# A change to a kernel

A Trainium2 kernel in raw Bass. Each change is traced through the code before it is run; then its result is given, and at the end why.

## The inputs

From the reference program:

~~~python
kernel_name = 'mk_cond_resid_d1_seqx_r4_ac04f9'
~~~

The reference program's inputs, by name, type and shape:

~~~text
x: float32 [32, 64, 1024]
cond_512: float32 [32, 128]
L0_cond_weights: float32 [4, 64, 64, 3]
L0_cond_biases: float32 [4, 64]
L0_cond_mod_w: float32 [4, 64, 128]
L0_cond_mod_b: float32 [4, 64]
~~~

## The kernel

This version passes the check below. Parts that the changes do not touch are left out, as marked.

~~~python
from contextlib import ExitStack
import concourse.bass as bass
from concourse import mybir
F32 = mybir.dt.float32
ACT = mybir.ActivationFunctionType
ALU = mybir.AluOpType
AX_X = mybir.AxisListType.X
P = 128
BLUR = (1, 3, 3, 1)
BLURS = (1, 6, 15, 20, 15, 6, 1)
V_A0, V_B0, V_E1, V_E2, V_D3, V_SB1, V_SB2, V_SQ1, NVEC = range(9)
W_S0, W_E1, W_ID, W_E2, W_A0, W_D3, W_C, NPV = range(8)
B_T, B_S, B_U, B_SS, NB = 0, 9, 13, 17, 19
def modulated_conv_kernel(nc, x, cond, weights, biases, mod_w, mod_b, out):
    B, C, L = x.shape
    LAYERS, _, _, K = weights.shape
    STYLE = cond.shape[1]
    QUADS = B // 4
    SCALE2 = 1.0 / (C * K * K)
    SCALE = float(SCALE2 ** 0.5)
    EPS = 1e-8
    BP = B + 2
    NR, NF, NH, NT = 5, 9, 7, 9
    EDGE = 4
    WXE, WX0, WY, WZ = EDGE + 5, EDGE + 3, EDGE + 2, EDGE + 1
    PADL = 4
    XW = L + 16
    ND, NI, NQ = 518, 258, 256
    LATE = 2
    NX, NO_T, NW = 4, 4, 2
    ctx = ExitStack()
    with ctx:
        def sb(name, shape, dt=F32):
            return ctx.enter_context(nc.sbuf_tensor(name, shape, dt))
        def ps(name, shape):
            return ctx.enter_context(nc.psum_tensor(name, shape, F32))
        def sem(name):
            return ctx.enter_context(nc.semaphore(name))
        def bufs(make, name, n, *a):
            return [make(f"{name}{s}", *a) for s in range(n)]
        ident = sb("ident", [P, P])
        ident2 = sb("ident2", [P, C])
        wn = sb("wn", [C, LAYERS, C, K])
        mwn = sb("mwn", [P, 2, STYLE])
        cn = sb("cn", [B, STYLE])
        bn = sb("bn", [2 * LAYERS, C])
        biases2 = sb("biases2", [P, 2, LAYERS])
        mbias, bias = biases2[:, 0], biases2[:, 1]
        mwT = sb("mwT", [P, LAYERS, C])
        cT = sb("cT", [P, B])
        style = sb("style", [P, LAYERS, B])
        style2 = sb("style2", [C, LAYERS, B])
        wsq = sb("wsq", [C, LAYERS, C, K])
        wsum = sb("wsum", [C, LAYERS, C])
        wsumT = sb("wsumT", [C, LAYERS, C])
# ... lines 56 to 59 left out
        dm = sb("dm", [P, LAYERS, B])
        vec = sb("vec", [P, NVEC, BP])
        pvec = sb("pvec", [P, NPV, B // 2])
        cid2 = sb("cid2", [C, 12, C])
        cid1 = sb("cid1", [C, 8, C])
        F_st = sb("F_st", [P, NF, C])
        V_st = sb("V_st", [P, K, C])
        W0_st = sb("W0_st", [P, K, C])
        G_mv = sb("G_mv", [P, K, C])
        w0T = sb("w0T", [C, K, C])
        w2T = sb("w2T", [C, K, C])
        sqrt_warm = sb("sqrt_warm", [P, 1])
        pe_warm = sb("pe_warm", [P, 256])
        y_st = sb("y_st", [P, 6, C])
        z_st = sb("z_st", [P, 3, P])
        o_st = sb("o_st", [P, 3, C])
        xe = sb("xe", [C, 2, B, WXE])
        xse = sb("xse", [C, 2, B, WXE])
        x0e = sb("x0e", [P, 2, B, WX0 + 1])
        ye = sb("ye", [P, 2, B, WY + 1])
        ze = sb("ze", [P, 2, B, WZ + 1])
        yc = sb("yc", [P, B])
        zc = sb("zc", [P, B])
        oe = sb("oe", [C, B, 2, EDGE])
# ... lines 84 to 97 left out
        ot = bufs(sb, "ot", NO_T, [P, 2, L])
        p_c = bufs(ps, "p_c", 2, [P, 2, 512])
        p_k = ps("p_k", [P, 2, 512])
        p_h = ps("p_h", [P, 2, 512])
        p_x, p_y = p_c
        padded = sem("padded")
        warm_made = sem("warm_made")
        zeroed = sem("zeroed")
        ident_made = sem("ident_made")
        ident2_made = sem("ident2_made")
        w_loaded = sem("w_loaded")
        mw_loaded = sem("mw_loaded")
        cond_loaded = sem("cond_loaded")
        b_loaded = sem("b_loaded")
        e_loaded = sem("e_loaded")
        x_loaded = bufs(sem, "x_loaded", NX)
        put = {n: sem(f"put_{n}") for n in ("styleT", "bias", "w2T", "wsumT", "style", "demod",
                                            "GT", "FT", "oT", "yst", "x0e", "ye", "ze", "oe", "yc", "zc", "oc")}
        copied = {n: sem(f"copied_{n}") for n in ("styleT", "wsumT", "w0T", "G_mv", "V_st", "W0_st", "F_st", "w2T", "o_st", "y_st")}
        made = {n: sem(f"made_{n}") for n in ("cid", "bias", "wsum", "style2", "s0", "dt", "e2", "e1", "a0", "vec",
                                              "z_st", "zc", "xse", "x0e", "ye", "ze", "yc", "c", "oe", "oep", "e_read",
                                              "id", "d3")}
        dve_step = sem("dve_step")
        act_step = sem("act_step")
        sqrt_done = sem("sqrt_done")
        A_made = sem("A_made")
# ... lines 124 to 131 left out
        T_sums = sem("T_sums")
        d_made = sem("d_made")
        dd_made = sem("dd_made")
        dx_made = sem("dx_made")
# ... lines 136 to 144 left out
        y02_made = sem("y02_made")
        y13_made = sem("y13_made")
        edge_put = sem("edge_put")
        edge_added = sem("edge_added")
        stored = bufs(sem, "stored", NO_T)
        def wait(eng, s, value):
            if value > 0:
                eng.wait_ge(s, value)
        def view(a, offset, dims):
            return bass.AP(a.tensor, a.offset + offset, [list(a.ap[0])] + [list(n) for n in dims])
        def col(v, n):
            return vec[:, v, n:n + 1]
        def pcol(v, n):
            return pvec[:, v, n:n + 1]
        def bank_bc1(q):
            return p_c[(q + 1) % 2] if q + 1 < QUADS else p_k
        def bank_bc3(q):
            return p_c[q % 2] if q + 1 < QUADS else p_h
        def add_ident(eng, q):
            wait(eng, T_ident, q)
            eng.tensor_tensor(di_sb[:], ident2[:].unsqueeze(1).to_broadcast([P, 2, C]),
                              pvec[:, W_ID, 2 * q:2 * q + 2].unsqueeze(2).to_broadcast([P, 2, C]), ALU.mult)\
                .then_inc(di_made, 1)
            eng.wait_ge(T_evac, 4 * (q + 1))
            eng.wait_ge(di_made, q + 1)
            w = Tw[q % NW][:, 4]
            eng.tensor_tensor(w, w, di_sb[:], ALU.add).then_inc(T_ident, 1)
        def sum_blocks(eng, q):
            w = Tw[q % NW]
            eng.wait_ge(T_ident, q + 1)
            eng.tensor_tensor(w[:, B_S:B_S + 4], w[:, 8:0:-2], w[:, 7:0:-2], ALU.add).then_inc(T_sums, 1)
            blk = 2 * C
            a = w[:]
            eng.tensor_tensor(w[:, B_U:B_U + 4].rearrange("p (a b) j c -> p a b (j c)", b=2),
                              view(a, 8 * blk, ((-4 * blk, 2), (-blk, 2), (1, blk))),
                              view(a, 6 * blk, ((-4 * blk, 2), (-blk, 2), (1, blk))), ALU.add).then_inc(T_sums, 1)
            eng.wait_ge(T_sums, 3 * q + 1)
            eng.tensor_tensor(w[:, B_SS:B_SS + 2], w[:, B_S:B_S + 4:2], w[:, B_S + 1:B_S + 4:2], ALU.add).then_inc(T_sums, 1)
        def make_dx(eng, q):
            eng.wait_ge(padded, NX)
            eng.wait_ge(x_loaded[q % NX], 32 * (q // NX + 1))
            wait(eng, bc2_done, q - 1)
            a = xin[q % NX][:]
            eng.tensor_tensor(dx_sb[q % 2][:], view(a, 1, ((XW, 2), (4, 2), (4, NI))),
                              view(a, 3, ((XW, 2), (0, 2), (4, NI))), ALU.subtract).then_inc(dx_made, 1)
        block = ctx.enter_context(nc.Block())
        @block.gpsimd
        def _(pool):
            pool.memset(ident[:], 0.0).then_inc(zeroed, 1)
            pool.wait_ge(zeroed, 1)
            pool.affine_select(out=ident[:], in_=ident[:], compare_op=ALU.not_equal, fill=1.0, base=0,
                               pattern=[[-1, P]], channel_multiplier=1).then_inc(ident_made, 1)
            for t in (z_st, xe, x0e, ye, ze, y_st):
                pool.memset(t[:], 0.0).then_inc(zeroed, 1)
            pool.wait_ge(ident_made, 1)
            pool.tensor_tensor(ident2[:], ident[:, 0:C], ident[:, C:P], ALU.add).then_inc(ident2_made, 1)
            pool.wait_ge(ident2_made, 1)
            pool.wait_ge(made["a0"], 2)
            make_dx(pool, 0)
            pool.wait_ge(dx_made, 1)
            pool.wait_ge(copied["w2T"], 1)
            for dst, k in ((z_st[C:P, 0, 0:C], 0), (z_st[0:C, 1, 0:C], 1), (z_st[0:C, 1, C:P], 0),
                           (z_st[C:P, 1, 0:C], 2), (z_st[C:P, 1, C:P], 1), (z_st[0:C, 2, C:P], 2)):
                pool.tensor_copy(dst, w2T[:, k]).then_inc(made["z_st"], 1)
            pool.wait_ge(made["z_st"], 6)
            pool.wait_ge(made["style2"], 1)
            pool.wait_ge(e_loaded, 32)
            for side in range(2):
                pool.tensor_tensor(xse[:, side], xe[:, side],
                                   style[0:C, 0, :].unsqueeze(2).to_broadcast([C, B, WXE]), ALU.mult)\
                    .then_inc(made["xse"], 1)
            n_edge = [0]
            def edge_step(ins):
                n_edge[0] += 1
                ins.then_inc(edge_added, 1)
                pool.wait_ge(edge_added, n_edge[0])
            def add_offset(dst, v, width):
                rows = dst.shape[0]
                for side in range(2):
                    d = dst[:, side, :, 1 - side:1 - side + width]
                    edge_step(pool.tensor_tensor(d, d, vec[0:rows, v, 0:B].unsqueeze(2).to_broadcast([rows, B, width]),
                                                 ALU.add))
            def finish_x0():
                pool.wait_ge(made["e_read"], 2)
                add_offset(x0e[0:C], V_B0, WX0)
                pool.tensor_copy(x0e[C:P, :, :, 0:WX0], x0e[0:C, :, :, 1:WX0 + 1]).then_inc(made["x0e"], 1)
                pool.wait_ge(made["x0e"], 1)
            def finish_y():
                pool.wait_ge(made["e_read"], 4)
                add_offset(ye[:], V_SB1, WY)
                for rows, side, n in ((slice(0, C), 0, 1), (slice(C, P), 1, WY - 1)):
                    pool.tensor_tensor(ye[rows, side, :, n], ye[rows, side, :, n], vec[rows, V_SQ1, 0:B], ALU.add)\
                        .then_inc(made["ye"], 1)
                    pool.wait_ge(made["ye"], 2 if side else 1)
            def finish_z():
                pool.wait_ge(made["e_read"], 6)
                add_offset(ze[:], V_SB2, WZ)
                edge_step(pool.tensor_tensor(xe[:], xe[:], bias[0:C, 3:4].unsqueeze(1).unsqueeze(1)
                                             .to_broadcast([C, 2, B, WXE]), ALU.add))
# ... lines 244 to 253 left out
            def put_edges(q):
                pool.wait_ge(made["oep"], 2)
                wait(pool, stored[q % NO_T], 32 * (q // NO_T))
                ends = view(ot[q % NO_T][:], 0, ((L, 2), (L - EDGE, 2), (1, EDGE)))
                pool.tensor_copy(ends, oep[:, 2 * q:2 * q + 2]).then_inc(edge_put, 1)
# ... lines 259 to 276 left out
        def _(sp):
            sp.dma_start(mwn[:], mod_w.rearrange("(t l) c s -> (l c) t s", t=2)).then_inc(mw_loaded, 16)
            sp.dma_start(wn[:], weights.rearrange("l o i k -> o l i k")).then_inc(w_loaded, 16)
            def load(q, j):
                wait(sp, x3_made, q - NX + 1)
                wait(sp, d_made, q - NX + 1)
                wait(sp, dx_made, q - NX + 1)
                b = 4 * q + 2 * j
                sp.dma_start(xin[q % NX][:, j, PADL:PADL + L], x[b:b + 2].rearrange("a c l -> (a c) l"))\
                    .then_inc(x_loaded[q % NX], 16)
            def store(q, j):
                sp.wait_ge(y02_made, 2 * q + 2)
                sp.wait_ge(y13_made, 2 * q + 2)
                sp.wait_ge(edge_put, q + 1)
                b = 4 * q + 2 * j
                sp.dma_start(out[b:b + 2].rearrange("i c l -> c i l"), ot[q % NO_T][j * C:(j + 1) * C])\
                    .then_inc(stored[q % NO_T], 16)
            def store_sample(q, i, j):
                sp.wait_ge(y02_made, 2 * q + i + 1)
                sp.wait_ge(y13_made, 2 * q + i + 1)
                sp.wait_ge(edge_put, q + 1)
                sp.dma_start(out[4 * q + 2 * j + i], ot[q % NO_T][j * C:(j + 1) * C, i]).then_inc(stored[q % NO_T], 16)
            for q in range(2):
                for j in range(2):
                    load(q, j)
            sp.wait_ge(zeroed, 3)
            sp.dma_start(xe[:, 0, :, 1:WXE], x[:, :, 0:WXE - 1].rearrange("b c n -> c b n")).then_inc(e_loaded, 16)
            sp.dma_start(xe[:, 1, :, 0:WXE - 1], x[:, :, L - WXE + 1:L].rearrange("b c n -> c b n")).then_inc(e_loaded, 16)
            for j in range(2):
                load(2, j)
            for q in range(QUADS):
                if q + 3 < QUADS:
                    sp.wait_ge(a2_done, q + 1)
                    for j in range(2):
                        load(q + 3, j)
                for r in (range(LATE + 1) if q == LATE else range(q, q + 1) if LATE < q < QUADS - 1 else ()):
                    for j in range(2):
                        store(r, j)
            for i in range(2):
                for j in range(2):
                    store_sample(QUADS - 1, i, j)
            for s in range(NO_T):
                n = len(range(s, QUADS, NO_T))
                sp.wait_ge(stored[s], 32 * n + (32 if s == (QUADS - 1) % NO_T else 0))
        @block.tensor
        def _(pe):
            def transposed(l, bank, c0):
                for k in range(K):
                    ins = pe.matmul(bank[0:C, c0 + k * C:c0 + (k + 1) * C], wn[:, l, :, k], ident[0:C, 0:C],
                                    start=True, stop=True)
                return ins
            def blurred_taps(l, bank, cid, n, par, k):
                for h in range(2):
                    b0 = 2 + par - k
                    ins = pe.matmul(bank[h * C:(h + 1) * C, 0:n * C], wn[:, l, :, k],
                                    cid[:, b0:b0 + 2 * n - 1:2, :], start=(k == 0), stop=(k == K - 1),
                                    skip_group_check=True)
                return ins
            def blurred_halves(l, bank, cid, n):
                for k in range(K):
                    for h in range(2):
                        b0 = 2 + h - k
                        ins = pe.matmul(bank[h * C:(h + 1) * C, 0:n * C], wn[:, l, :, k],
                                        cid[:, b0:b0 + 2 * n - 1:2, :], start=(k == 0), stop=(k == K - 1),
                                        skip_group_check=True)
                return ins
# ... lines 343 to 353 left out
            for h in range(2):
                ins = pe.matmul(p_h[h * C:(h + 1) * C, 1, 0:2 * LAYERS], bn[:], ident[0:2 * LAYERS, 0:2 * LAYERS],
                                start=True, stop=True)
            ins.then_inc(put["bias"], 1)
            pe.wait_ge(w_loaded, 16)
            pe.wait_ge(made["cid"], 1)
            blurred_taps(1, p_h[:, 0], cid2, 5, 0, 0)
            pe.wait_ge(copied["styleT"], 1)
            for l in range(LAYERS):
                ins = pe.matmul(p_x[0:C, 1, l * B:(l + 1) * B], mwT[:, l], cT[:], start=True, stop=True)
            ins.then_inc(put["style"], 1)
            def sums_turned(half):
                pe.wait_ge(made["wsum"], 2 - half)
                for l in (2 * half, 2 * half + 1):
                    ins = pe.transpose(p_k[0:C, half, l * C:(l + 1) * C], wsum[:, l, :], ident[0:C, 0:C])
                ins.then_inc(put["wsumT"], 1)
            sums_turned(1)
            sums_turned(0)
            blurred_taps(1, p_h[:, 0], cid2, 5, 0, 1)
            for half in (1, 0):
                pe.wait_ge(copied["wsumT"], 2 - half)
                pe.wait_ge(made["style2"], 1)
                for l in (2 * half, 2 * half + 1):
                    ins = pe.matmul(p_k[0:C, half, 256 + l * B:256 + (l + 1) * B], wsumT[:, l], style2[:, l, :],
                                    start=True, stop=True)
                ins.then_inc(put["demod"], 1)
            for a in range(K):
                for h in range(2):
                    ins = pe.matmul(p_y[h * C:(h + 1) * C, 1, a * C:(a + 1) * C], wn[:, 3, :, K - 1 - a], ident[0:C, 0:C],
                                    start=True, stop=True)
            ins.then_inc(put["GT"], 1)
            blurred_taps(1, p_h[:, 0], cid2, 5, 0, 2).then_inc(put["FT"], 1)
            for k in range(K):
                ins = blurred_taps(1, p_x[:, 0], cid2, 4, 1, k)
            ins.then_inc(put["FT"], 1)
            transposed(0, p_y[:, 0], 0)
            transposed(2, p_y[:, 0], 256).then_inc(put["w2T"], 1)
            pe.wait_ge(made["dt"], 4)
            for j in range(len(BLUR)):
                ins = pe.matmul(p_x[0:C, 1, j * C:(j + K) * C], cid1[:, 2 + j], wn[:, 1].rearrange("o i k -> o k i"),
                                start=(j == 0), stop=(j == len(BLUR) - 1), skip_group_check=True)
            ins.then_inc(put["yst"], 1)
            def compose_R(q, bank):
                pe.wait_ge(A_made, 2 * (q + 1))
                if q > 1:
                    pe.wait_ge(T_evac, 4 * q)
                for b in range(K):
                    for i in range(2):
                        for j in range(2):
                            rows = slice(j * C, (j + 1) * C)
                            ins = pe.matmul(bank[i * C:(i + 1) * C, j, b * C:(b + K) * C], V_st[rows, K - 1 - b, :],
                                            A_sb[q % 2][rows, i], start=(b == 0), stop=(b == K - 1),
                                            skip_group_check=True)
                ins.then_inc(R_done, 1)
            def compose_H(q):
                pe.wait_ge(R_evac, 2 * (q + 1))
                if q > 0:
                    pe.wait_ge(T_evac, 4 * q - 2)
                for f in range(NF):
                    par = f % 2
                    n = 3 - par
                    to = (f + par) // 2
                    for i in range(2):
                        rows = slice(i * C, (i + 1) * C)
                        for j in range(2):
                            ins = pe.matmul(p_k[j * C:(j + 1) * C, i, to * C:(to + n) * C], F_st[rows, f, :],
                                            R_sb[q % 2][rows, j, par::2], start=(f == 0), stop=(f == NF - 1),
                                            skip_group_check=True)
                ins.then_inc(H_done, 1)
            def compose_T(q):
                pe.wait_ge(H_evac, 2 * (q + 1))
                wait(pe, T_evac, 4 * q)
                if q == 0:
                    pe.wait_ge(copied["W0_st"], 2)
                    pe.wait_ge(R_evac, 4)
                if 2 <= q <= 3:
                    pe.wait_ge(made["e_read"], 2 * (q + 1))
                for k, first, n in ((2, 0, NH), (1, 1, NH), (0, 2, NH - 1)):
                    for i in range(2):
                        for j in range(2):
                            rows = slice(j * C, (j + 1) * C)
                            pe.matmul(p_h[i * C:(i + 1) * C, j, first * C:(first + n) * C], W0_st[rows, k, :],
                                      H_sb[rows, i, 0:n], start=(k == 2), stop=(k == 0), skip_group_check=True)
                for i in range(2):
                    for j in range(2):
                        rows = slice(j * C, (j + 1) * C)
                        ins = pe.matmul(p_k[i * C:(i + 1) * C, j, NH * C:(NH + 1) * C], W0_st[rows, 0, :],
                                        H_sb[rows, i, NH - 1], start=True, stop=True, skip_group_check=True)
                ins.then_inc(T_done, 1)
            def part(q, bank, blocks, moving):
                for n, blk in enumerate(blocks):
                    for i in range(2):
                        rows = slice(i * C, (i + 1) * C)
                        for j in range(2):
                            ins = pe.matmul(bank[j * C:(j + 1) * C, i], Tw[q % NW][rows, blk, j, :],
                                            moving(rows, j, n), start=(n == 0), stop=(n == len(blocks) - 1),
                                            skip_group_check=True)
                return ins
            def parity(bank, h):
                return bank[:, :, h::2]
            def half(bank, h):
                return bank[:, :, h * NQ:(h + 1) * NQ]
            def product_a2(q):
                bank = p_c[q % 2]
                pe.wait_ge(T_sums, 3 * (q + 1))
                wait(pe, y02_made, 2 * q)
                pe.wait_ge(x3_made, q + 1)
                part(q, bank[:, :, 0:NQ], (B_SS, B_SS + 1, 0), lambda rows, j, n: x3[rows, j, n:n + NQ]).then_inc(a2_done, 1)
            def product_bc2(q):
                bank = p_c[(q + 1) % 2]
                pe.wait_ge(dx_made, q + 1)
                wait(pe, y13_made, 2 * q)
                a = dx_sb[q % 2]
                part(q, parity(bank, 0), (B_S, B_S + 2, 0), lambda rows, j, n: a[rows, j, 0, n:n + NQ])
                part(q, parity(bank, 1), (B_S + 1, B_S + 3), lambda rows, j, n: a[rows, j, 1, n:n + NQ]).then_inc(bc2_done, 1)
            def product_a13(q):
                bank = p_c[q % 2]
                pe.wait_ge(d_made, q + 1)
                pe.wait_ge(t_made, 2 * (q + 1))
                def odd(of):
                    return lambda rows, j, n: d_sb[q % 2][rows, j, of, 1 + 2 * n:1 + 2 * n + 2 * NQ - 1:2]
                part(q, half(bank, 0), (B_U, B_U + 2, 0), odd(0))
                part(q, half(bank, 1), (B_U + 1, B_U + 3), odd(1)).then_inc(a13_done, 1)
            def product_bc1(q):
                bank = bank_bc1(q)
                pe.wait_ge(dd_made, q + 1)
                if q + 1 < QUADS:
                    pe.wait_ge(s_made, 2 * (q + 1))
                part(q, parity(bank, 0), (8, 4, 0), lambda rows, j, n: dd_sb[rows, j, 0, 0, n:n + NQ])
                part(q, parity(bank, 1), (6, 2), lambda rows, j, n: dd_sb[rows, j, 0, 1, n:n + NQ]).then_inc(bc1_done, 1)
            def product_bc3(q):
                bank = bank_bc3(q)
                if q + 1 < QUADS:
                    pe.wait_ge(e_made, 4 * (q + 1))
                part(q, parity(bank, 0), (7, 3), lambda rows, j, n: dd_sb[rows, j, 1, 0, n:n + NQ])
                part(q, parity(bank, 1), (5, 1), lambda rows, j, n: dd_sb[rows, j, 1, 1, n:n + NQ]).then_inc(bc3_done, 1)
            p_e = p_h[:, 0]
            def edge_x0():
                pe.wait_ge(made["xse"], 2)
                pe.wait_ge(copied["w0T"], 1)
                for k in range(K):
                    for side in range(2):
                        ins = pe.matmul(p_y[side * C:(side + 1) * C, 0, 0:B * WX0], w0T[:, k, :],
                                        xse[:, side, :, k:k + WX0], start=(k == 0), stop=(k == K - 1),
                                        skip_group_check=True)
                ins.then_inc(put["x0e"], 1)
            def edge_y():
                pe.wait_ge(made["x0e"], 1)
                pe.wait_ge(copied["y_st"], 2)
                pe.wait_ge(T_evac, 8)
                for k, rows in ((0, P), (2, C)):
                    c = 4 - 2 * k
                    ins = pe.matmul(p_e[:, 0:2 * B * WY], y_st[0:rows, c:c + 2, :].rearrange("p a c -> p (a c)"),
                                    x0e[0:rows, :, :, k:k + WY], start=(k == 0), stop=(k == 2))
                ins.then_inc(put["ye"], 1)
            def edge_z():
                pe.wait_ge(made["ye"], 2)
                for k in range(3):
                    ins = pe.matmul(p_e[:, 0:2 * B * WZ], z_st[:, k, :], ye[:, :, :, k:k + WZ],
                                    start=(k == 0), stop=(k == 2))
                ins.then_inc(put["ze"], 1)
# ... lines 515 to 525 left out
            compose_R(0, p_k)
            pe.wait_ge(copied["F_st"], 2)
            pe.wait_ge(made["bias"], 1)
            compose_R(1, p_h)
            pe.wait_ge(made["vec"], 1)
            for k in range(K):
                ins = pe.matmul(p_x[0:C, 0, 0:B], wn[:, 1, :, k], vec[0:C, V_B0, 0:B], start=(k == 0),
                                stop=(k == K - 1))
            ins.then_inc(put["yc"], 1)
            compose_H(0)
            pe.wait_ge(copied["G_mv"], 1)
            blurred_halves(3, p_y[:, 1], cid1, 3).then_inc(put["oT"], 1)
            compose_T(0)
            pe.wait_ge(made["z_st"], 6)
            pe.wait_ge(made["yc"], 1)
            pe.wait_ge(copied["y_st"], 2)
            for k in range(3):
                ins = pe.matmul(p_x[:, 1, 0:B], z_st[:, k, :], yc[:], start=(k == 0), stop=(k == 2))
            ins.then_inc(put["zc"], 1)
            compose_H(1)
            edge_x0()
            pe.wait_ge(made["zc"], 1)
            pe.wait_ge(copied["o_st"], 1)
            for k in range(3):
# ... lines 550 to 575 left out
        def _(act):
            def copy(o, a, signal=act_step, scale=1.0):
                act.activation(o, a, ACT.Copy, scale=scale).then_inc(signal, 1)
            act.dma_start(cn[:], cond).then_inc(cond_loaded, 16)
            act.dma_start(bn[0:LAYERS], mod_b).then_inc(b_loaded, 16)
            act.dma_start(bn[LAYERS:2 * LAYERS], biases).then_inc(b_loaded, 16)
            act.wait_ge(padded, 1)
            act.activation(sqrt_warm[:], xin[0][:, 0, 0:1], ACT.Sqrt)
            def copy_taps(l, to, name):
                for h in range(2):
                    copy(to[h * C:(h + 1) * C], wn[:, l].rearrange("o i k -> o k i"), copied[name])
            act.wait_ge(w_loaded, 16)
            copy_taps(2, V_st, "V_st")
# ... lines 589 to 591 left out
            for n, half in enumerate((1, 0)):
                of = slice(2 * half, 2 * half + 2)
                act.wait_ge(put["wsumT"], n + 1)
                copy(wsumT[:, of], p_k[0:C, half, 2 * half * C:2 * (half + 1) * C].rearrange("p (l c) -> p l c", c=C),
                     copied["wsumT"])
            act.wait_ge(put["GT"], 1)
            copy(G_mv[:], p_y[:, 1, 0:K * C].rearrange("p (a c) -> p a c", c=C), copied["G_mv"])
            act.wait_ge(put["FT"], 1)
            copy(F_st[:, 0:NF:2], p_h[:, 0, 0:5 * C].rearrange("p (a c) -> p a c", c=C), copied["F_st"], 1.0 / 32)
            for n, half in enumerate((1, 0)):
                of = slice(2 * half, 2 * half + 2)
                act.wait_ge(made["dt"], 2 * (n + 1))
                act.activation(dq[:, of], dt_[:, of], ACT.Sqrt).then_inc(sqrt_done, 1)
            def make_A(q):
                wait(act, R_done, q - 1)
                for i in range(2):
                    act.activation(A_sb[q % 2][:, i], G_mv[:], ACT.Copy, scale=pcol(W_E2, 2 * q + i)).then_inc(A_made, 1)
            def evac_R(q, bank):
                act.wait_ge(R_done, q + 1)
                wait(act, H_done, q - 1)
                for j in range(2):
                    act.activation(R_sb[q % 2][:, j], bank[:, j, 0:NR * C].rearrange("p (a c) -> p a c", c=C), ACT.Copy,
                                   scale=pcol(W_E1, 2 * q + j)).then_inc(R_evac, 1)
            def evac_H(q):
                act.wait_ge(H_done, q + 1)
                wait(act, T_done, q)
                for i in range(2):
                    act.activation(H_sb[:, i], p_k[:, i, 0:NH * C].rearrange("p (a c) -> p a c", c=C), ACT.Copy,
                                   scale=pcol(W_A0, 2 * q + i)).then_inc(H_evac, 1)
# ... lines 621 to 629 left out
            def make_x3(q):
                act.wait_ge(padded, NX)
                act.wait_ge(x_loaded[q % NX], 32 * (q // NX + 1))
                wait(act, a2_done, q)
                act.activation(x3[:], view(xin[q % NX][:], 3, ((XW, 2), (4, NI))), ACT.Copy).then_inc(x3_made, 1)
            def evac_t(q):
                act.wait_ge(a2_done, q + 1)
                wait(act, s_made, 2 * (q - 1))
                for i in range(2):
                    act.activation(t_sb[q % 2][:, i], p_c[q % 2][:, i, 0:NQ], ACT.Identity, bias=pcol(W_C, 2 * q + i),
                                   scale=pcol(W_D3, 2 * q + i)).then_inc(t_made, 1)
            act.wait_ge(put["FT"], 2)
            copy(F_st[:, 1:NF:2], p_x[:, 0, 0:4 * C].rearrange("p (a c) -> p a c", c=C), copied["F_st"], 1.0 / 32)
            act.wait_ge(put["w2T"], 1)
            copy(w2T[:], p_y[0:C, 0, 256:256 + 3 * C].rearrange("p (k c) -> p k c", c=C), copied["w2T"])
            act.wait_ge(made["e2"], 2)
            act.wait_ge(copied["G_mv"], 1)
            make_A(0)
            make_A(1)
            act.wait_ge(put["yst"], 1)
            act.wait_ge(zeroed, 7)
            copy(y_st[0:C], p_x[0:C, 1, 0:6 * C].rearrange("p (a c) -> p a c", c=C), copied["y_st"], 0.25)
            copy(y_st[C:P, 4:6], p_x[0:C, 1, 2 * C:4 * C].rearrange("p (a c) -> p a c", c=C), copied["y_st"], 0.25)
            act.wait_ge(made["e1"], 2)
            evac_R(0, p_k)
            copy(w0T[:], p_y[0:C, 0, 0:3 * C].rearrange("p (k c) -> p k c", c=C), copied["w0T"])
            evac_R(1, p_h)
            copy_taps(0, W0_st, "W0_st")
            act.wait_ge(made["a0"], 2)
            evac_H(0)
            act.wait_ge(put["oT"], 1)
            copy(o_st[:], p_y[:, 1, 0:3 * C].rearrange("p (a c) -> p a c", c=C), copied["o_st"], 0.125)
            make_x3(0)
# ... lines 663 to 675 left out
                    evac_R(q + 2, p_k)
                if q + 3 < QUADS:
                    make_A(q + 3)
        @block.vector
        def _(dve):
            n_step = [0]
            n_made = {}
# ... lines 683 to 692 left out
            def then():
                dve.wait_ge(*last[0])
            def tt(o, a, b, op, name=None):
                step(dve.tensor_tensor(o, a, b, op), name)
            def ts(o, a, s1, s2=None, op0=ALU.mult, op1=ALU.bypass, name=None):
                if s2 is None:
                    step(dve.tensor_scalar(o, a, s1, None, op0), name)
                else:
                    step(dve.tensor_scalar(o, a, s1, s2, op0, op1), name)
            def stt(o, a, s1, b, op0, op1, name=None):
                step(dve.scalar_tensor_tensor(out=o, in0=a, scalar=s1, in1=b, op0=op0, op1=op1), name)
            dve.memset(pe_warm[:], 0.0).then_inc(warm_made, 1)
            for b in range(NX):
                dve.memset(xin[b][:, :, 0:PADL], 0.0)
                dve.memset(xin[b][:, :, PADL + L:XW], 0.0).then_inc(padded, 1)
            dve.memset(vec[:], 0.0).then_inc(padded, 1)
            for t in (cid2, cid1):
                dve.memset(t[:], 0.0).then_inc(padded, 1)
            dve.wait_ge(ident_made, 1)
            dve.wait_ge(padded, NX + 3)
            for cid, coefs in ((cid2, BLURS), (cid1, BLUR)):
                for j, v in enumerate(coefs):
                    ts(cid[:, 2 + j], ident[0:C, 0:C], float(v),
                       name="cid" if cid is cid1 and j == len(coefs) - 1 else None)
            dve.wait_ge(w_loaded, 16)
            for of in (slice(2, 4), slice(0, 2)):
                tt(wsq[:, of], wn[:, of], wn[:, of], ALU.mult)
                then()
                step(dve.tensor_reduce(wsum[:, of], wsq[:, of], AX_X, ALU.add), "wsum")
# ... lines 722 to 725 left out
            def gi(a, h):
                return a[:, h::2]
            def gj(a, h):
                return a.rearrange("p (q j i) -> p q j i", j=2, i=2)[:, :, h]
            def pgi(v, h):
                return pvec[halves[h], v]
            def pgj(v, h):
                return pvec[halves[h], v].rearrange("p (q i) -> p q i", i=2)
# ... lines 734 to 760 left out
            def make_d(q):
                dve.wait_ge(padded, NX)
                dve.wait_ge(x_loaded[q % NX], 32 * (q // NX + 1))
                wait(dve, a13_done, q - 1)
                wait(dve, dd_made, q - 1)
                a = xin[q % NX][:]
                dve.tensor_tensor(d_sb[q % 2][:], view(a, 0, ((XW, 2), (2, 2), (2, ND))),
                                  view(a, 1, ((XW, 2), (0, 2), (2, ND))), ALU.subtract).then_inc(d_made, 1)
            def make_dd(q):
                dve.wait_ge(d_made, q + 1)
                wait(dve, bc3_done, q)
                a = d_sb[q % 2][:]
                dve.tensor_tensor(dd_sb[:].rearrange("p j t s n -> p (j t) s n"), view(a, 0, ((ND, 4), (2, 2), (2, NI))),
                                  view(a, 1, ((ND, 4), (0, 2), (2, NI))), ALU.subtract).then_inc(dd_made, 1)
# ... lines 775 to 804 left out
            def scale_edge(stage, p_stage, dst, scale, width):
                rows = dst.shape[0]
                dve.wait_ge(put[stage], 1)
                for side in range(2):
                    tt(dst[:, side, :, 1 - side:1 - side + width], p_stage(side, width),
                       vec[0:rows, scale, 0:B].unsqueeze(2).to_broadcast([rows, B, width]), ALU.mult, "e_read")
            def one_after_the_other(side, width):
                return p_h[:, 0, side * B * width:(side + 1) * B * width].rearrange("p (b n) -> p b n", n=width)
            def one_below_the_other(bank):
                return lambda side, width: bank[side * C:(side + 1) * C, 0, 0:B * width]\
                    .rearrange("p (b n) -> p b n", n=width)
            def edge_out():
                dve.wait_ge(put["oe"], 1)
                for side in range(2):
                    tt(oe[:, :, side, :], one_below_the_other(p_h)(side, EDGE),
                       vec[0:C, V_D3, 0:B].unsqueeze(2).to_broadcast([C, B, EDGE]), ALU.mult, "e_read")
# ... lines 821 to 841 left out
            ts(vec[:, V_SQ1, 0:B], vec[:, V_SB1, 0:B], -0.125)
            dve.wait_ge(put["yc"], 1)
            for rows in halves:
                tt(yc[rows], p_x[0:C, 0, 0:B], vec[0:C, V_E1, 0:B], ALU.mult)
            then()
            tt(yc[:], vec[:, V_SB1, 0:B], yc[:], ALU.add, "yc")
            tt(vec[:, V_E2, 0:B], style[:, 3, :], dm[:, 2, :], ALU.mult)
# ... lines 849 to 889 left out
_INS = ["x", "cond_512", "L0_cond_weights", "L0_cond_biases", "L0_cond_mod_w", "L0_cond_mod_b"]
def kernel(**inputs):
# ... lines 892 to 897 left out
    for name in _INS:
        a = _np.ascontiguousarray(inputs[name])
        arrays[f"in_{name}_dram"] = a
        args.append(nc.dram_tensor(f"in_{name}_dram", a.shape, _mybir.dt.from_np(a.dtype), kind="ExternalInput").ap())
    shape = inputs["x"].shape
    args.append(nc.dram_tensor("out_0_dram", shape, _mybir.dt.float32, kind="ExternalOutput").ap())
# ... lines 904 to 907 left out
~~~

## The check

Each version is built for the chip and then run in the instruction-level simulator with its race detector on. The run must end, and the outputs must be finite and agree with the reference within bounds. A version can fail by a data race, a semaphore race, a deadlock, NaN or inf, wrong values, a read of memory that it has not written, or a refusal by the build. The simulator fills memory that was never written with NaN and refuses most reads of bytes that still belong to an earlier tile.

## Change 1, to the kernel above

~~~diff
--- before.py
+++ after.py
@@ -41,6 +41,7 @@
         ident = sb("ident", [P, P])
         ident2 = sb("ident2", [P, C])
         wn = sb("wn", [C, LAYERS, C, K])
+        w1n = sb("w1n", [P, C, K])
         mwn = sb("mwn", [P, 2, STYLE])
         cn = sb("cn", [B, STYLE])
         bn = sb("bn", [2 * LAYERS, C])
@@ -60,8 +61,10 @@
         dm = sb("dm", [P, LAYERS, B])
         vec = sb("vec", [P, NVEC, BP])
         pvec = sb("pvec", [P, NPV, B // 2])
-        cid2 = sb("cid2", [C, 12, C])
+        cid2 = sb("cid2", [P, 12, C])
         cid1 = sb("cid1", [C, 8, C])
+        coef = sb("coef", [C, len(BLUR), 1])
+        prod = sb("prod", [C, K, len(BLUR), C])
         F_st = sb("F_st", [P, NF, C])
         V_st = sb("V_st", [P, K, C])
         W0_st = sb("W0_st", [P, K, C])
@@ -106,17 +109,20 @@
         ident_made = sem("ident_made")
         ident2_made = sem("ident2_made")
         w_loaded = sem("w_loaded")
+        w1_loaded = sem("w1_loaded")
         mw_loaded = sem("mw_loaded")
         cond_loaded = sem("cond_loaded")
         b_loaded = sem("b_loaded")
         e_loaded = sem("e_loaded")
         x_loaded = bufs(sem, "x_loaded", NX)
-        put = {n: sem(f"put_{n}") for n in ("styleT", "bias", "w2T", "wsumT", "style", "demod",
-                                            "GT", "FT", "oT", "yst", "x0e", "ye", "ze", "oe", "yc", "zc", "oc")}
-        copied = {n: sem(f"copied_{n}") for n in ("styleT", "wsumT", "w0T", "G_mv", "V_st", "W0_st", "F_st", "w2T", "o_st", "y_st")}
-        made = {n: sem(f"made_{n}") for n in ("cid", "bias", "wsum", "style2", "s0", "dt", "e2", "e1", "a0", "vec",
+        put = {n: sem(f"put_{n}") for n in ("styleT", "bias", "w2T", "w0T", "wsumT", "style", "demod",
+                                            "GT", "FT", "oT", "x0e", "ye", "ze", "oe", "yc", "zc", "oc")}
+        copied = {n: sem(f"copied_{n}") for n in ("styleT", "wsumT", "w0T", "G_mv", "V_st", "W0_st", "F_st", "w2T", "o_st")}
+        made = {n: sem(f"made_{n}") for n in ("cid", "bias", "wsum", "style2", "s0", "dt", "e2", "e1", "a0", "vec", "y_st",
                                               "z_st", "zc", "xse", "x0e", "ye", "ze", "yc", "c", "oe", "oep", "e_read",
                                               "id", "d3")}
+        coef_made = sem("coef_made")
+        blur_step = sem("blur_step")
         dve_step = sem("dve_step")
         act_step = sem("act_step")
         sqrt_done = sem("sqrt_done")
@@ -174,12 +180,12 @@
             eng.wait_ge(T_ident, q + 1)
             eng.tensor_tensor(w[:, B_S:B_S + 4], w[:, 8:0:-2], w[:, 7:0:-2], ALU.add).then_inc(T_sums, 1)
             blk = 2 * C
+            eng.wait_ge(T_sums, 3 * q + 1)
+            eng.tensor_tensor(w[:, B_SS:B_SS + 2], w[:, B_S:B_S + 4:2], w[:, B_S + 1:B_S + 4:2], ALU.add).then_inc(T_sums, 1)
             a = w[:]
             eng.tensor_tensor(w[:, B_U:B_U + 4].rearrange("p (a b) j c -> p a b (j c)", b=2),
                               view(a, 8 * blk, ((-4 * blk, 2), (-blk, 2), (1, blk))),
                               view(a, 6 * blk, ((-4 * blk, 2), (-blk, 2), (1, blk))), ALU.add).then_inc(T_sums, 1)
-            eng.wait_ge(T_sums, 3 * q + 1)
-            eng.tensor_tensor(w[:, B_SS:B_SS + 2], w[:, B_S:B_S + 4:2], w[:, B_S + 1:B_S + 4:2], ALU.add).then_inc(T_sums, 1)
         def make_dx(eng, q):
             eng.wait_ge(padded, NX)
             eng.wait_ge(x_loaded[q % NX], 32 * (q // NX + 1))
@@ -187,6 +193,11 @@
             a = xin[q % NX][:]
             eng.tensor_tensor(dx_sb[q % 2][:], view(a, 1, ((XW, 2), (4, 2), (4, NI))),
                               view(a, 3, ((XW, 2), (0, 2), (4, NI))), ALU.subtract).then_inc(dx_made, 1)
+        def store_sample(eng, q, i, j):
+            eng.wait_ge(y02_made, 2 * q + i + 1)
+            eng.wait_ge(y13_made, 2 * q + i + 1)
+            eng.wait_ge(edge_put, q + 1)
+            eng.dma_start(out[4 * q + 2 * j + i], ot[q % NO_T][j * C:(j + 1) * C, i]).then_inc(stored[q % NO_T], 16)
         block = ctx.enter_context(nc.Block())
         @block.gpsimd
         def _(pool):
@@ -194,25 +205,38 @@
             pool.wait_ge(zeroed, 1)
             pool.affine_select(out=ident[:], in_=ident[:], compare_op=ALU.not_equal, fill=1.0, base=0,
                                pattern=[[-1, P]], channel_multiplier=1).then_inc(ident_made, 1)
+            pool.wait_ge(ident_made, 1)
+            pool.tensor_tensor(ident2[:], ident[:, 0:C], ident[:, C:P], ALU.add).then_inc(ident2_made, 1)
             for t in (z_st, xe, x0e, ye, ze, y_st):
                 pool.memset(t[:], 0.0).then_inc(zeroed, 1)
-            pool.wait_ge(ident_made, 1)
-            pool.tensor_tensor(ident2[:], ident[:, 0:C], ident[:, C:P], ALU.add).then_inc(ident2_made, 1)
-            pool.wait_ge(ident2_made, 1)
+            for j, v in enumerate(BLUR):
+                pool.memset(coef[:, j], v / 4).then_inc(coef_made, 1)
+            pool.wait_ge(zeroed, 7)
+            pool.wait_ge(coef_made, len(BLUR))
             pool.wait_ge(made["a0"], 2)
-            make_dx(pool, 0)
-            pool.wait_ge(dx_made, 1)
             pool.wait_ge(copied["w2T"], 1)
             for dst, k in ((z_st[C:P, 0, 0:C], 0), (z_st[0:C, 1, 0:C], 1), (z_st[0:C, 1, C:P], 0),
                            (z_st[C:P, 1, 0:C], 2), (z_st[C:P, 1, C:P], 1), (z_st[0:C, 2, C:P], 2)):
                 pool.tensor_copy(dst, w2T[:, k]).then_inc(made["z_st"], 1)
             pool.wait_ge(made["z_st"], 6)
-            pool.wait_ge(made["style2"], 1)
+            pool.wait_ge(made["yc"], 1)
+            make_dx(pool, 0)
             pool.wait_ge(e_loaded, 32)
             for side in range(2):
                 pool.tensor_tensor(xse[:, side], xe[:, side],
                                    style[0:C, 0, :].unsqueeze(2).to_broadcast([C, B, WXE]), ALU.mult)\
                     .then_inc(made["xse"], 1)
+            n = len(BLUR)
+            for k in range(K):
+                pool.tensor_tensor(prod[:, k], wn[:, 1, :, k].unsqueeze(1).to_broadcast([C, n, C]),
+                                   coef[:].to_broadcast([C, n, C]), ALU.mult).then_inc(blur_step, 1)
+            pool.wait_ge(T_sums, 3)
+            for k in range(K):
+                pool.wait_ge(blur_step, K + k)
+                pool.tensor_tensor(y_st[0:C, k:k + n], y_st[0:C, k:k + n], prod[:, k], ALU.add).then_inc(blur_step, 1)
+            pool.wait_ge(blur_step, 2 * K)
+            pool.tensor_copy(y_st[C:P, 4:6], y_st[0:C, 2:4]).then_inc(made["y_st"], 1)
+            pool.wait_ge(made["y_st"], 1)
             n_edge = [0]
             def edge_step(ins):
                 n_edge[0] += 1
@@ -291,11 +315,6 @@
                 b = 4 * q + 2 * j
                 sp.dma_start(out[b:b + 2].rearrange("i c l -> c i l"), ot[q % NO_T][j * C:(j + 1) * C])\
                     .then_inc(stored[q % NO_T], 16)
-            def store_sample(q, i, j):
-                sp.wait_ge(y02_made, 2 * q + i + 1)
-                sp.wait_ge(y13_made, 2 * q + i + 1)
-                sp.wait_ge(edge_put, q + 1)
-                sp.dma_start(out[4 * q + 2 * j + i], ot[q % NO_T][j * C:(j + 1) * C, i]).then_inc(stored[q % NO_T], 16)
             for q in range(2):
                 for j in range(2):
                     load(q, j)
@@ -313,8 +332,7 @@
                     for j in range(2):
                         store(r, j)
             for i in range(2):
-                for j in range(2):
-                    store_sample(QUADS - 1, i, j)
+                store_sample(sp, QUADS - 1, i, 0)
             for s in range(NO_T):
                 n = len(range(s, QUADS, NO_T))
                 sp.wait_ge(stored[s], 32 * n + (32 if s == (QUADS - 1) % NO_T else 0))
@@ -325,12 +343,12 @@
                     ins = pe.matmul(bank[0:C, c0 + k * C:c0 + (k + 1) * C], wn[:, l, :, k], ident[0:C, 0:C],
                                     start=True, stop=True)
                 return ins
-            def blurred_taps(l, bank, cid, n, par, k):
+            def blurred_taps(even, odd, k):
                 for h in range(2):
-                    b0 = 2 + par - k
-                    ins = pe.matmul(bank[h * C:(h + 1) * C, 0:n * C], wn[:, l, :, k],
-                                    cid[:, b0:b0 + 2 * n - 1:2, :], start=(k == 0), stop=(k == K - 1),
-                                    skip_group_check=True)
+                    pe.matmul(even[h * C:(h + 1) * C, 0:5 * C], wn[:, 1, :, k], cid2[0:C, 2 - k:2 - k + 9:2, :],
+                              start=(k == 0), stop=(k == K - 1), skip_group_check=True)
+                    ins = pe.matmul(odd[h * C:(h + 1) * C, 0:4 * C], w1n[C:P, :, k], cid2[C:P, 3 - k:3 - k + 7:2, :],
+                                    start=(k == 0), stop=(k == K - 1), skip_group_check=True)
                 return ins
             def blurred_halves(l, bank, cid, n):
                 for k in range(K):
@@ -357,7 +375,8 @@
             ins.then_inc(put["bias"], 1)
             pe.wait_ge(w_loaded, 16)
             pe.wait_ge(made["cid"], 1)
-            blurred_taps(1, p_h[:, 0], cid2, 5, 0, 0)
+            pe.wait_ge(w1_loaded, 16)
+            blurred_taps(p_h[:, 0], p_y[:, 0], 0)
             pe.wait_ge(copied["styleT"], 1)
             for l in range(LAYERS):
                 ins = pe.matmul(p_x[0:C, 1, l * B:(l + 1) * B], mwT[:, l], cT[:], start=True, stop=True)
@@ -369,7 +388,7 @@
                 ins.then_inc(put["wsumT"], 1)
             sums_turned(1)
             sums_turned(0)
-            blurred_taps(1, p_h[:, 0], cid2, 5, 0, 1)
+            blurred_taps(p_h[:, 0], p_y[:, 0], 1)
             for half in (1, 0):
                 pe.wait_ge(copied["wsumT"], 2 - half)
                 pe.wait_ge(made["style2"], 1)
@@ -377,22 +396,14 @@
                     ins = pe.matmul(p_k[0:C, half, 256 + l * B:256 + (l + 1) * B], wsumT[:, l], style2[:, l, :],
                                     start=True, stop=True)
                 ins.then_inc(put["demod"], 1)
+            blurred_taps(p_h[:, 0], p_y[:, 0], 2).then_inc(put["FT"], 1)
             for a in range(K):
                 for h in range(2):
                     ins = pe.matmul(p_y[h * C:(h + 1) * C, 1, a * C:(a + 1) * C], wn[:, 3, :, K - 1 - a], ident[0:C, 0:C],
                                     start=True, stop=True)
             ins.then_inc(put["GT"], 1)
-            blurred_taps(1, p_h[:, 0], cid2, 5, 0, 2).then_inc(put["FT"], 1)
-            for k in range(K):
-                ins = blurred_taps(1, p_x[:, 0], cid2, 4, 1, k)
-            ins.then_inc(put["FT"], 1)
-            transposed(0, p_y[:, 0], 0)
-            transposed(2, p_y[:, 0], 256).then_inc(put["w2T"], 1)
-            pe.wait_ge(made["dt"], 4)
-            for j in range(len(BLUR)):
-                ins = pe.matmul(p_x[0:C, 1, j * C:(j + K) * C], cid1[:, 2 + j], wn[:, 1].rearrange("o i k -> o k i"),
-                                start=(j == 0), stop=(j == len(BLUR) - 1), skip_group_check=True)
-            ins.then_inc(put["yst"], 1)
+            transposed(2, p_x[:, 0], 256).then_inc(put["w2T"], 1)
+            transposed(0, p_x[:, 0], 0).then_inc(put["w0T"], 1)
             def compose_R(q, bank):
                 pe.wait_ge(A_made, 2 * (q + 1))
                 if q > 1:
@@ -455,7 +466,7 @@
                 return bank[:, :, h * NQ:(h + 1) * NQ]
             def product_a2(q):
                 bank = p_c[q % 2]
-                pe.wait_ge(T_sums, 3 * (q + 1))
+                pe.wait_ge(T_sums, 3 * q + 2)
                 wait(pe, y02_made, 2 * q)
                 pe.wait_ge(x3_made, q + 1)
                 part(q, bank[:, :, 0:NQ], (B_SS, B_SS + 1, 0), lambda rows, j, n: x3[rows, j, n:n + NQ]).then_inc(a2_done, 1)
@@ -470,6 +481,7 @@
                 bank = p_c[q % 2]
                 pe.wait_ge(d_made, q + 1)
                 pe.wait_ge(t_made, 2 * (q + 1))
+                pe.wait_ge(T_sums, 3 * (q + 1))
                 def odd(of):
                     return lambda rows, j, n: d_sb[q % 2][rows, j, of, 1 + 2 * n:1 + 2 * n + 2 * NQ - 1:2]
                 part(q, half(bank, 0), (B_U, B_U + 2, 0), odd(0))
@@ -499,7 +511,7 @@
                 ins.then_inc(put["x0e"], 1)
             def edge_y():
                 pe.wait_ge(made["x0e"], 1)
-                pe.wait_ge(copied["y_st"], 2)
+                pe.wait_ge(made["y_st"], 1)
                 pe.wait_ge(T_evac, 8)
                 for k, rows in ((0, P), (2, C)):
                     c = 4 - 2 * k
@@ -529,7 +541,7 @@
             compose_R(1, p_h)
             pe.wait_ge(made["vec"], 1)
             for k in range(K):
-                ins = pe.matmul(p_x[0:C, 0, 0:B], wn[:, 1, :, k], vec[0:C, V_B0, 0:B], start=(k == 0),
+                ins = pe.matmul(p_x[0:C, 1, 256:256 + B], wn[:, 1, :, k], vec[0:C, V_B0, 0:B], start=(k == 0),
                                 stop=(k == K - 1))
             ins.then_inc(put["yc"], 1)
             compose_H(0)
@@ -538,7 +550,6 @@
             compose_T(0)
             pe.wait_ge(made["z_st"], 6)
             pe.wait_ge(made["yc"], 1)
-            pe.wait_ge(copied["y_st"], 2)
             for k in range(3):
                 ins = pe.matmul(p_x[:, 1, 0:B], z_st[:, k, :], yc[:], start=(k == 0), stop=(k == 2))
             ins.then_inc(put["zc"], 1)
@@ -577,6 +588,7 @@
             def copy(o, a, signal=act_step, scale=1.0):
                 act.activation(o, a, ACT.Copy, scale=scale).then_inc(signal, 1)
             act.dma_start(cn[:], cond).then_inc(cond_loaded, 16)
+            act.dma_start(w1n[C:P], weights[1]).then_inc(w1_loaded, 16)
             act.dma_start(bn[0:LAYERS], mod_b).then_inc(b_loaded, 16)
             act.dma_start(bn[LAYERS:2 * LAYERS], biases).then_inc(b_loaded, 16)
             act.wait_ge(padded, 1)
@@ -594,14 +606,12 @@
                 act.wait_ge(put["wsumT"], n + 1)
                 copy(wsumT[:, of], p_k[0:C, half, 2 * half * C:2 * (half + 1) * C].rearrange("p (l c) -> p l c", c=C),
                      copied["wsumT"])
-            act.wait_ge(put["GT"], 1)
-            copy(G_mv[:], p_y[:, 1, 0:K * C].rearrange("p (a c) -> p a c", c=C), copied["G_mv"])
-            act.wait_ge(put["FT"], 1)
-            copy(F_st[:, 0:NF:2], p_h[:, 0, 0:5 * C].rearrange("p (a c) -> p a c", c=C), copied["F_st"], 1.0 / 32)
             for n, half in enumerate((1, 0)):
                 of = slice(2 * half, 2 * half + 2)
                 act.wait_ge(made["dt"], 2 * (n + 1))
                 act.activation(dq[:, of], dt_[:, of], ACT.Sqrt).then_inc(sqrt_done, 1)
+            act.wait_ge(put["GT"], 1)
+            copy(G_mv[:], p_y[:, 1, 0:K * C].rearrange("p (a c) -> p a c", c=C), copied["G_mv"])
             def make_A(q):
                 wait(act, R_done, q - 1)
                 for i in range(2):
@@ -638,21 +648,19 @@
                 for i in range(2):
                     act.activation(t_sb[q % 2][:, i], p_c[q % 2][:, i, 0:NQ], ACT.Identity, bias=pcol(W_C, 2 * q + i),
                                    scale=pcol(W_D3, 2 * q + i)).then_inc(t_made, 1)
-            act.wait_ge(put["FT"], 2)
-            copy(F_st[:, 1:NF:2], p_x[:, 0, 0:4 * C].rearrange("p (a c) -> p a c", c=C), copied["F_st"], 1.0 / 32)
-            act.wait_ge(put["w2T"], 1)
-            copy(w2T[:], p_y[0:C, 0, 256:256 + 3 * C].rearrange("p (k c) -> p k c", c=C), copied["w2T"])
             act.wait_ge(made["e2"], 2)
             act.wait_ge(copied["G_mv"], 1)
             make_A(0)
+            act.wait_ge(put["FT"], 1)
+            copy(F_st[:, 0:NF:2], p_h[:, 0, 0:5 * C].rearrange("p (a c) -> p a c", c=C), copied["F_st"], 1.0 / 32)
             make_A(1)
-            act.wait_ge(put["yst"], 1)
-            act.wait_ge(zeroed, 7)
-            copy(y_st[0:C], p_x[0:C, 1, 0:6 * C].rearrange("p (a c) -> p a c", c=C), copied["y_st"], 0.25)
-            copy(y_st[C:P, 4:6], p_x[0:C, 1, 2 * C:4 * C].rearrange("p (a c) -> p a c", c=C), copied["y_st"], 0.25)
+            copy(F_st[:, 1:NF:2], p_y[:, 0, 0:4 * C].rearrange("p (a c) -> p a c", c=C), copied["F_st"], 1.0 / 32)
             act.wait_ge(made["e1"], 2)
             evac_R(0, p_k)
-            copy(w0T[:], p_y[0:C, 0, 0:3 * C].rearrange("p (k c) -> p k c", c=C), copied["w0T"])
+            act.wait_ge(put["w2T"], 1)
+            copy(w2T[:], p_x[0:C, 0, 256:256 + 3 * C].rearrange("p (k c) -> p k c", c=C), copied["w2T"])
+            act.wait_ge(put["w0T"], 1)
+            copy(w0T[:], p_x[0:C, 0, 0:3 * C].rearrange("p (k c) -> p k c", c=C), copied["w0T"])
             evac_R(1, p_h)
             copy_taps(0, W0_st, "W0_st")
             act.wait_ge(made["a0"], 2)
@@ -676,6 +684,8 @@
                     evac_R(q + 2, p_k)
                 if q + 3 < QUADS:
                     make_A(q + 3)
+            for i in range(2):
+                store_sample(act, QUADS - 1, i, 1)
         @block.vector
         def _(dve):
             n_step = [0]
@@ -708,11 +718,11 @@
             dve.memset(vec[:], 0.0).then_inc(padded, 1)
             for t in (cid2, cid1):
                 dve.memset(t[:], 0.0).then_inc(padded, 1)
-            dve.wait_ge(ident_made, 1)
+            dve.wait_ge(ident2_made, 1)
             dve.wait_ge(padded, NX + 3)
             for cid, coefs in ((cid2, BLURS), (cid1, BLUR)):
                 for j, v in enumerate(coefs):
-                    ts(cid[:, 2 + j], ident[0:C, 0:C], float(v),
+                    ts(cid[:, 2 + j], ident2[0:cid.shape[0]], float(v),
                        name="cid" if cid is cid1 and j == len(coefs) - 1 else None)
             dve.wait_ge(w_loaded, 16)
             for of in (slice(2, 4), slice(0, 2)):
@@ -842,7 +852,7 @@
             ts(vec[:, V_SQ1, 0:B], vec[:, V_SB1, 0:B], -0.125)
             dve.wait_ge(put["yc"], 1)
             for rows in halves:
-                tt(yc[rows], p_x[0:C, 0, 0:B], vec[0:C, V_E1, 0:B], ALU.mult)
+                tt(yc[rows], p_x[0:C, 1, 256:256 + B], vec[0:C, V_E1, 0:B], ALU.mult)
             then()
             tt(yc[:], vec[:, V_SB1, 0:B], yc[:], ALU.add, "yc")
             tt(vec[:, V_E2, 0:B], style[:, 3, :], dm[:, 2, :], ALU.mult)
~~~

### Trace

1. Hunks, in order.
- New SBUF `w1n`, `coef`, `prod`; `cid2` grows to P partitions.
- Semaphores `w1_loaded`, `coef_made`, `blur_step`, `put["w0T"]`, `made["y_st"]` appear; `put["yst"]` and `copied["y_st"]` go.
- `sum_blocks`: the SS add now precedes the U add.
- `store_sample` takes an engine; ACT issues j=1.
- Pool: `ident2` earlier, coefficient memsets, `make_dx(0)` later, `y_st` built on Pool, waits on `ident2_made`, `dx_made` and `style2` dropped.
- PE: even taps go to `p_h[:, 0]` and odd taps to `p_y[:, 0]`; w2T and w0T go to `p_x[:, 0]`; the `dt` wait and yst matmuls are removed; T_sums waits are split; yc moves to `p_x[0:C, 1, 256:]`.
- ACT: `w1n` DMA, reordered copies, stores at the end.
- DVE: waits on `ident2_made`, builds `cid` from `ident2`, reads yc at its new place.

2. Tap values. Odd taps before: `b0 = 2 + par - k` with par 1, n 4 gives 3-k to 3-k+7 step 2. Now `cid2[C:P, 3 - k:3 - k + 7:2, :]` is the same: k=0 blocks 3,5,7,9; k=2 blocks 1,3,5,7. Even taps are 2-k to 2-k+9, as before. Rows C to P of `cid2` come from `ident2`, whose row p has a 1 at p mod C, so the upper half is also a scaled identity. `weights[1]` is (o, i, k), the layout of `wn[:, 1]`. `w1n[C:P]` is read after `w1_loaded` 16, and only those rows are read. `cid2` is fully memset, then `padded` NX+3 precedes the multiplies. Both operands of the odd matmul start at partition 64, a legal row tile.

3. Do two row tiles meet in one bank? Rows 0-63 write `p_h` bank 0 and rows 64-127 write `p_y` bank 0. The Trainium skill's PSUM page forbids different row tiles in one bank at once; these banks differ. The open group in `p_y` bank 0 shares it with no other printed matmul before k=2, and GT writes `p_y[:, 1]`, another 2 KiB bank. The earlier styleT writes are in left-out lines; whether they use `p_y` bank 0 before `copied["styleT"]` cannot be seen.

4. F_st copies. `put["FT"]` is now 1, on the last odd matmul; TensorE matmuls complete in program order, as the Trainium skill's TensorE page states, so the even ones are done too. ACT copies even from `p_h`, odd from `p_y`. PE waits `copied["F_st"]` 2 before `compose_R(1, p_h)`. `edge_x0` overwrites `p_y` bank 0 later on PE than that wait.

5. Can ACT read w2T in `p_x` bank 0 while PE writes w0T there? `put["w2T"]` fires before the w0T transposes, so that wait alone would allow a bank conflict. But the copy follows `evac_R(0, p_k)`, which has `act.wait_ge(R_done, q + 1)`; `compose_R(0)` is after both transposes on PE. The conflict is excluded. While ACT reads bank 0, PE may write yc in bank 1; zc, also in bank 1, comes later. `product_a2(0)` needs `x3_made` 1, which ACT raises after both copies.

6. yc in `p_x` bank 1 follows `made["vec"]`, hence the DVE reads of style there. B columns from 256 fit. The next bank 1 write, zc, waits `made["yc"]`, whose producer follows the DVE reads. The three yc matmuls run start, middle, stop with no other group between in that bank.

7. The removed `pe.wait_ge(made["dt"], 4)`: does compose_R(0) now overwrite demod data in `p_k`? ACT's sqrt loop waits `made["dt"]` 4 before `make_A(0)`, and PE waits `A_made` 2. Transitively ordered. That loop now precedes the G_mv copy; PE reaches demod needing `copied["styleT"]`, wsumT and style2, all earlier, so no cycle forms.

8. `y_st` values. Old: block j+k receives BLUR[j]·w[o,i,k], scaled 0.25. New: `prod[:, k]` is [C,4,C] with v/4, added to `y_st[0:C, k:k + n]`; k=0 blocks 0-3, k=2 blocks 2-5. Same sum. `blur_step`: three products reach 3; adds wait 3, 4, 5; the copy waits 6. The zero background is ordered by `zeroed` 7 (ident plus six), coefficients by `coef_made` 4. Rows C:P blocks 4-5 receive blocks 2-3, as before. `edge_y` waits `made["y_st"]` 1. `wn` is loaded: DVE waited `w_loaded` before a0. All operands are SBUF, legal for Pool.

9. Removed Pool waits. `ident2_made`: if Pool uses `ident2` later, DVE waited for it before producing `made["a0"]`, which Pool waits for. `style2`: Pool waits a0 and yc, far behind style in DVE's dependency chain. `dx_made`: PE waits for it itself. ACT's old `zeroed` 7 wait also ordered DVE writes of x0e against the memset; now Pool waits 7 before xse, PE waits xse, DVE waits `put["x0e"]`. SP's `zeroed` 3 still means xe, since `ident2` uses another semaphore.

10. Does `pool.wait_ge(T_sums, 3)` wait on Pool itself? The call sites of `sum_blocks` are left out. If Pool ran block 0 after this line, it would hang; if DVE does, the chain is compose_T(0), evacuation, add_ident, sums, none needing `y_st`: edge_y comes after T_evac 8. xse is made before the wait, so `edge_x0` and the x0e scaling can proceed. Pool's wait on yc needs only PE and DVE work. The printed lines show no cycle.

11. T_sums split. For q=0: S gives 1, SS waits 1 and gives 2, U gives 3. `product_a2(0)` waits 2 and reads SS and block 0. a13 waits 3 before U blocks. For q=1: 5 and 6. bc2 reads S blocks without its own wait; its call order is left out, but S is the first increment. U now may still read Tw after a2; bc3 reads blocks 1-7 only, which U does not write.

12. Stores. Last slot receives four DMAs, 64, equal to 32 + 32 for the last quad, and SP waits `32 * n + 32` there. Two queues raise it, yet only the full total meets the wait. Pool's earlier wait on `stored` for that slot precedes `edge_put` of the last quad, so the ACT increments cannot meet it. ACT is HWDGE, legal for a plain store.

13. Space: 768 + 16 + 3072 bytes per partition are added, small; `cid2` keeps its per-partition size.

14. No fault is reached in printed lines. The riskiest access is ACT's w2T read in the bank PE fills with w0T, closed by `R_done` in `evac_R(0, p_k)`. Residual doubt lies in the unseen `sum_blocks` caller and styleT bank. The forecast is a pass.

Verdict before the run: it passes the check (chance of passing: 77 in 100).

### Result

The version passed the check. It also gave the right result on a Trainium2 chip.

## Why change 1 passed

A near version failed with a data race:

~~~text
RaceCondition: Serialization hazard (Pool instruction with Q7 core 4 writing SBUF partitions 64-79 then Pool instruction with Q7 core 0 writing SBUF partitions 64-79): the earlier instruction is Pool instruction #14 and engine Pool is only synchronized with Pool instructions through #8 when the current instruction issues; two Q7 cores both reading, or both writing, the same 16 SBUF partitions at the same time can corrupt data and hang the Pool engine (seen on trn2 hardware). Make the Pool engine wait for the earlier instruction's completion before it issues the current one.
Earlier instruction:
[cut]
~~~

From that version to this one:

~~~diff
--- before.py
+++ after.py
@@ -212,5 +212,6 @@
             for j, v in enumerate(BLUR):
                 pool.memset(coef[:, j], v / 4).then_inc(coef_made, 1)
-            pool.wait_ge(ident2_made, 1)
+            pool.wait_ge(zeroed, 7)
+            pool.wait_ge(coef_made, len(BLUR))
             pool.wait_ge(made["a0"], 2)
             pool.wait_ge(copied["w2T"], 1)
@@ -226,6 +227,4 @@
                                    style[0:C, 0, :].unsqueeze(2).to_broadcast([C, B, WXE]), ALU.mult)\
                     .then_inc(made["xse"], 1)
-            pool.wait_ge(zeroed, 7)
-            pool.wait_ge(coef_made, len(BLUR))
             n = len(BLUR)
             for k in range(K):
~~~

The weak place is the start of the Pool stream. Change 1 moves the `ident2` addition ahead of the memsets, which run from partition 0 over up to 128 rows. The first copy after them writes `z_st[C:P, 0, 0:C]`, which starts at partition 64. By the message's rule the cores count from an operand's start, so core 4 writes partitions 64-79 in a full-height memset and core 0 writes them in that copy. Different tensors do not help, because the rule concerns partitions.

In this version `pool.wait_ge(zeroed, 7)` stands before the copies and covers all seven memsets counted on `zeroed`.

The near version had only `pool.wait_ge(ident2_made, 1)` there, and `zeroed` 7 came after the xse products. Its message says Pool was synchronized through #8 while #14 was outstanding. The `ident2` addition is followed by the six memsets of the loop, `y_st` last, and then by four `coef` memsets that cover only the first C rows, so #8 is likely that addition, #14 likely the `y_st` memset, and the later instruction likely the first `z_st` copy.

In the earlier passing kernel the `ident2` addition came after the memsets, so `ident2_made` covered them, and the `dx_made` wait stood before the copies as well. The Trainium skill's GPSIMD page agrees that consecutive Pool instructions are no barrier between cores. The near version on a chip: not run.

The trace in hindsight. The forecast was right. One sentence is false: step 10 says that Pool's wait on yc needs only PE and DVE work. PE reaches the yc matmuls only after its waits on `A_made` 2 and `copied["F_st"]` 2, which ACT raises. The printed ACT lines before those increments wait on PE and DVE, not on the later Pool work, so the step's conclusion stands. The deciding risk was nevertheless not reached: step 8 uses `zeroed` 7 only for the zero background of `y_st`, and step 9 weighs the dropped `ident2_made` wait only for reads of `ident2`. Neither asks which Q7 core writes partitions 64-79 in a memset and then in a `z_st[C:P]` copy. Step 14 put the riskiest access in PSUM instead. Steps 3 and 10 left open the styleT bank and the caller of `sum_blocks`; the pass shows that neither fails in the simulator, and the chip run gave the right result.

To carry over. When a Pool instruction is moved ahead of others, check whether its semaphore wait also covered them, and whether a later Pool operand starting at partition 64 reaches the partitions of an earlier one starting at 0 without a completion wait between.
